# A change to a kernel

A Trainium2 kernel in raw Bass. Each change is traced through the code before it is run; then its result is given, and at the end why.

## The inputs

From the reference program:

~~~python
kernel_name = 'mk_conv_preact_d2_conv_nhwc16_8150a6'
_drawn_inputs = setup_inputs
def setup_inputs(seed: int = 0):
    np.random.seed(seed)
    _w = jnp.asarray
    def _rec_inputs():
        import jax
        import jax.numpy as jnp
        _gk = jax.random.key(seed)
        x = -7.109e-05 + 0.9999 * jax.random.normal(jax.random.fold_in(_gk, 1), (64, 256, 256, 16), jnp.float32)
        return x
    x = _rec_inputs()
    def _L0_conv_setup():
        import jax, jax.numpy as jnp
        import numpy as np
        from jax import lax
        N, H, W, C = (64, 256, 256, 16)
        O, K = (16, 3)
        key = jax.random.key(seed)
        k_in, k_u, k_v, k_w = jax.random.split(key, 4)
        u = jax.random.normal(k_u, (O, K), dtype=jnp.float32) * np.sqrt(2.0 / (O + K)).astype(np.float32)
        v = jax.random.normal(k_v, (O, K), dtype=jnp.float32) * np.sqrt(2.0 / (O + K)).astype(np.float32)
        w = jax.random.normal(k_w, (O, C), dtype=jnp.float32) * np.sqrt(2.0 / (O + C)).astype(np.float32)
        b = jnp.zeros((O,), dtype=jnp.float32)
        inputs = jax.random.normal(k_in, (N, H, W, C), dtype=jnp.float32)
        return {'inputs': inputs, 'u': u, 'v': v, 'w': w, 'b': b}
    _L0_conv_all = _L0_conv_setup()
    _L0_conv_in = {k: v for k, v in _L0_conv_all.items() if k in ('u', 'v', 'w', 'b', )}
    del _L0_conv_all
    def _L1_conv_setup():
        import jax, jax.numpy as jnp
        import numpy as np
        from jax import lax
        N, H, W, C = (64, 256, 256, 16)
        O, K = (16, 3)
        key = jax.random.key(seed)
        k_in, k_u, k_v, k_w = jax.random.split(key, 4)
        u = jax.random.normal(k_u, (O, K), dtype=jnp.float32) * np.sqrt(2.0 / (O + K)).astype(np.float32)
        v = jax.random.normal(k_v, (O, K), dtype=jnp.float32) * np.sqrt(2.0 / (O + K)).astype(np.float32)
        w = jax.random.normal(k_w, (O, C), dtype=jnp.float32) * np.sqrt(2.0 / (O + C)).astype(np.float32)
        b = jnp.zeros((O,), dtype=jnp.float32)
        inputs = jax.random.normal(k_in, (N, H, W, C), dtype=jnp.float32)
        return {'inputs': inputs, 'u': u, 'v': v, 'w': w, 'b': b}
    _L1_conv_all = _L1_conv_setup()
    _L1_conv_in = {k: v for k, v in _L1_conv_all.items() if k in ('u', 'v', 'w', 'b', )}
    del _L1_conv_all
    return {
        "x": x,
        "L0_conv_u": _L0_conv_in["u"],
        "L0_conv_v": _L0_conv_in["v"],
        "L0_conv_w": _L0_conv_in["w"],
        "L0_conv_b": _L0_conv_in["b"],
        "L1_conv_u": _L1_conv_in["u"],
        "L1_conv_v": _L1_conv_in["v"],
        "L1_conv_w": _L1_conv_in["w"],
        "L1_conv_b": _L1_conv_in["b"],
    }
def setup_inputs(seed=0):
    import zlib
    import numpy as np
    out = dict(_drawn_inputs(seed))
    spreads = {'L0_conv_b': (0.0, 0.1), 'L1_conv_b': (0.0, 0.1)}
    factors = {}
    for name, (base, spread) in spreads.items():
        noise = np.random.default_rng([zlib.crc32(name.encode()), seed]).standard_normal(out[name].shape)
        drawn = base * np.exp(spread * noise) if base else spread * noise
        out[name] = jnp.asarray(drawn.astype(out[name].dtype))
    for name, factor in factors.items():
        out[name] = (out[name] * factor).astype(out[name].dtype)
    return out
~~~

## The kernel

This version passes the check below.

~~~python
from contextlib import ExitStack
import numpy as np
import concourse.bass as bass
from concourse import mybir
IMAGES, H, W, C = 64, 256, 256, 16
P = 128
Q = 32
QUADS = 4
EPS = 1e-5
GN_GROUPS = 8
TAPS = 3
SIDES = 2
PAIRS = W // 2
SLOTS = PAIRS // QUADS
EACH = 8
ROUNDS = SLOTS // EACH
HQ = H // QUADS
HALVES = 2
HP = H + 2
HQP = HQ + 2
WIDE = EACH * HQ
ROW = W * C
BANK = 512
COUNT = H * W * 2
NTAP = SIDES * TAPS
FOLDS = 2 * ROUNDS - 1
FOLD = EACH // 2
PRM = Q * (1 + SIDES + TAPS) + 1
CST = Q * (SIDES + SIDES + 1) + 2
TURNS = HALVES * ROUNDS + 1
HALO0, HALO1 = 2 * (QUADS - 1), QUADS
ODDS_SUM, ODDS_PAD = 1, 2
EVENS_SUM = 2
HOOK_AFTER = 2
def freed(f):
    return slice(max(EACH * f - 1, 0), SLOTS if f == ROUNDS - 1 else EACH * (f + 1) - 1)
def freed_with(k):
    return next(f for f in range(ROUNDS) if k < freed(f).stop)
def round_of(y, p, f):
    before = ROUNDS * (2 * p - (p > 0)) if y == 0 else ROUNDS * (2 * p + 2 - (p == IMAGES - 1))
    return before + f
def small_products():
    order = [("sum", 0, 0)]
    for p in range(IMAGES + 1):
        if p < IMAGES:
            order.append(("bias", 0, p))
        if p:
            order.append(("bias", 1, p - 1))
        if p < IMAGES:
            order.append(("sum", 1, p))
        if p + 1 < IMAGES:
            order.append(("sum", 0, p + 1))
    return {key: n for n, key in enumerate(order)}
MINI = small_products()
def norms_before(y, p):
    return 2 * p + y
def squares_at(kind, p):
    if kind == "odds":
        return ROUNDS * (2 * p + 2) + (ROUNDS - 1 if p + 1 < IMAGES else 0)
    return ROUNDS * (2 * p + 1)
def build(nc, x, params, consts, out):
    fp32 = mybir.dt.float32
    ALU = mybir.AluOpType
    ACT = mybir.ActivationFunctionType
    AX = mybir.AxisListType
    x_rows = x.rearrange("n (g a) (q w) c -> n a g q (w c)", a=HALVES, q=QUADS)
    out_rows = out.rearrange("n (g a) (q w) c -> n a g q (w c)", a=HALVES, q=QUADS)
    with ExitStack() as ctx:
        def sb(name, shape):
            return ctx.enter_context(nc.sbuf_tensor(name, shape, fp32))
        def sem(name):
            return ctx.enter_context(nc.semaphore(name))
        raw = sb("raw", [P, HALVES, ROW])
        N0 = sb("evens", [P, PAIRS + 1, HQP])
        T1 = [sb(f"odds{i}", [P, SLOTS + 1, HP]) for i in range(2)]
        T2 = sb("result", [P, QUADS, EACH, HQ])
        pixels = sb("pixels", [P, HALVES, ROW])
        R = sb("relu", [P, QUADS, WIDE])
        fold = sb("fold", [P, QUADS, FOLD * HQ])
        junk = sb("junk", [P, QUADS, WIDE + HQ])
        par = [sb(f"parameters{y}", [P, PRM]) for y in range(2)]
        cst = sb("constants", [P, CST])
        w_plain = [sb("weights0", [P, (2 * NTAP + 2) * Q]), sb("weights1", [P, (NTAP + 1) * Q])]
        w0 = sb("scaled0", [P, (2 * NTAP + 2) * Q])
        w1 = [sb(f"scaled1{i}", [P, (NTAP + 1) * Q]) for i in range(2)]
        mixed = sb("mixed", [P, SIDES, Q])
        zeros = sb("zeros", [P, PAIRS + 1])
        acc = [sb(f"partial{y}", [P, ROUNDS]) for y in range(2)]
        acc_relu = sb("partial_relu", [P, ROUNDS])
        sums = [sb(f"sums{y}", [P, 2]) for y in range(2)]
        mom = [sb(f"moments{y}", [P, 2]) for y in range(2)]
        center = [mom[y][:, 0:1] for y in range(2)]
        small = [sb(f"small{y}", [P, 4]) for y in range(2)]
        scale = sb("scale", [P, 2])
        edge = sb("edge", [P, 1])
        bias = sb("bias", [P, 2])
        ps_y = ctx.enter_context(nc.psum_tensor("ps_y", [P, QUADS, BANK], fp32))
        ps_x = ctx.enter_context(nc.psum_tensor("ps_x", [P, QUADS, BANK], fp32))
        perm = cst[:, 0:SIDES * Q].rearrange("p (s m) -> p s m", s=SIDES)
        keep_side = cst[:, SIDES * Q:2 * SIDES * Q].rearrange("p (s m) -> p s m", s=SIDES)
        same_group = cst[:, 2 * SIDES * Q:(2 * SIDES + 1) * Q]
        keep = cst[:, CST - 2:CST - 1]
        drop = cst[:, CST - 1:CST]
        const_in = sem("const_in")
        zeros_set = sem("zeros_set")
        build_step = sem("build_step")
        image_in = [sem(f"image_in{a}") for a in range(HALVES)]
        image_out = [sem(f"image_out{a}") for a in range(HALVES)]
        turned_in = sem("turned_in")
        halo0 = sem("halo0")
        halo1 = sem("halo1")
        reduced0 = sem("reduced0")
        reduced1 = sem("reduced1")
        norm_step = sem("norm_step")
        rooted = sem("rooted")
        scaled0 = sem("scaled0")
        scaled1 = sem("scaled1")
        padded0 = sem("padded0")
        padded1 = sem("padded1")
        y_filled = sem("y_filled")
        x_filled = sem("x_filled")
        mini_filled = sem("mini_filled")
        mini_read = sem("mini_read")
        inverted = sem("inverted")
        added = sem("added")
        squared = sem("squared")
        relued = sem("relued")
        folded = sem("folded")
        turned_out = sem("turned_out")
        block = ctx.enter_context(nc.Block())
        @block.sync
        def _(sp):
            for y in range(2):
                sp.dma_start(par[y][:], params[y]).then_inc(const_in, 16)
            sp.dma_start(cst[:], consts).then_inc(const_in, 16)
            def load(p, f, a):
                if p >= IMAGES:
                    return
                if p:
                    sp.wait_ge(turned_in, TURNS * (p - 1) + (TURNS if f == ROUNDS - 1 else HALVES * (f + 1)))
                if ROUNDS * p + f:
                    sp.wait_ge(image_in[a], 16 * (ROUNDS * p + f))
                part = slice(Q * freed(f).start, Q * freed(f).stop)
                sp.dma_start(raw[:, a, :].rearrange("p (q y) -> p q y", q=QUADS)[:, :, part],
                             x_rows[p, a][:, :, part]).then_inc(image_in[a], 16)
            def store(p, f, a):
                if p < 0:
                    return
                sp.wait_ge(turned_out, HALVES * (ROUNDS * p + f) + a + 1)
                if ROUNDS * p + f:
                    sp.wait_ge(image_out[a], 16 * (ROUNDS * p + f))
                part = slice(Q * EACH * f, Q * EACH * (f + 1))
                sp.dma_start(out_rows[p, a][:, :, part],
                             pixels[:, a, :].rearrange("p (q y) -> p q y", q=QUADS)[:, :, part]
                             ).then_inc(image_out[a], 16)
            def pass_on(n, loaded, stored):
                if n:
                    sp.wait_ge(x_filled, n)
                load(*loaded)
                sp.wait_ge(y_filled, n + 1)
                store(*stored)
            for p in range(2):
                for f in range(ROUNDS):
                    for a in range(HALVES):
                        if p == 0 or f < ROUNDS - 1 or a == 0:
                            load(p, f, a)
            for p in range(IMAGES + 1):
                if p < IMAGES:
                    pass_on(round_of(0, p, 0), (p + 1, 3, 1), (p - 2, 1, 1))
                    pass_on(round_of(0, p, 1), (p + 2, 0, 0), (p - 2, 2, 0))
                    pass_on(round_of(0, p, 2), (p + 2, 0, 1), (p - 2, 2, 1))
                    pass_on(round_of(0, p, 3), (p + 2, 1, 0), (p - 2, 3, 0))
                else:
                    store(p - 2, 1, 1)
                    store(p - 2, 2, 0)
                    store(p - 2, 2, 1)
                    store(p - 2, 3, 0)
                if p:
                    pass_on(round_of(1, p - 1, 0), (p + 2, 1, 1), (p - 2, 3, 1))
                    pass_on(round_of(1, p - 1, 1), (p + 2, 2, 0), (p - 1, 0, 0))
                    pass_on(round_of(1, p - 1, 2), (p + 2, 2, 1), (p - 1, 0, 1))
                    pass_on(round_of(1, p - 1, 3), (p + 2, 3, 0), (p - 1, 1, 0))
                else:
                    load(p + 2, 1, 1)
                    load(p + 2, 2, 0)
                    load(p + 2, 2, 1)
                    load(p + 2, 3, 0)
            store(IMAGES - 1, 1, 1)
            for f in (2, 3):
                for a in range(HALVES):
                    store(IMAGES - 1, f, a)
            for a in range(HALVES):
                sp.wait_ge(image_out[a], 16 * ROUNDS * IMAGES)
        @block.gpsimd
        def _(pool):
            nc.gpsimd.memset(zeros[:], 0.0).then_inc(zeros_set, 1)
            def chunk(d):
                return N0[:, 1:1 + PAIRS, 1:1 + HQ].rearrange("p (q k) h -> p q k h", q=QUADS)[
                    :, :, FOLD * d:FOLD * (d + 1), :]
            def halo_of_evens(p):
                pool.wait_ge(turned_in, TURNS * (p + 1))
                pool.wait_ge(folded, FOLDS * (p + 1))
                for r in range(QUADS - 1):
                    above, below = slice(Q * r, Q * (r + 1)), slice(Q * (r + 1), Q * (r + 2))
                    if r:
                        pool.wait_ge(halo0, HALO0 * p + 2 * r)
                    nc.gpsimd.tensor_copy(N0[above, :, 1 + HQ], N0[below, :, 1]).then_inc(halo0, 1)
                    pool.wait_ge(halo0, HALO0 * p + 2 * r + 1)
                    nc.gpsimd.tensor_copy(N0[below, :, 0], N0[above, :, HQ]).then_inc(halo0, 1)
            def halo_of_odds(p):
                pool.wait_ge(added, round_of(0, p, 0) + 1)
                pool.wait_ge(halo0, HALO0 * (p + 1))
                t = T1[p % 2]
                for q in range(QUADS):
                    of = (q + 1) % QUADS
                    if q:
                        pool.wait_ge(halo1, HALO1 * p + q)
                    nc.gpsimd.tensor_copy(t[Q * q:Q * (q + 1), SLOTS, 1:1 + H],
                                          t[Q * of:Q * (of + 1), 0, 1:1 + H]).then_inc(halo1, 1)
            def folds(p):
                to = fold[:].rearrange("p q (k h) -> p q k h", h=HQ)
                for d in range(1, 2 * ROUNDS):
                    pool.wait_ge(turned_in, TURNS * p + HALVES * (freed_with(FOLD * d + FOLD - 1) + 1))
                    if d == 1:
                        if p:
                            pool.wait_ge(reduced0, p)
                            pool.wait_ge(halo1, HALO1 * p)
                    else:
                        pool.wait_ge(folded, FOLDS * p + d - 1)
                    nc.gpsimd.tensor_tensor(to, chunk(0) if d == 1 else to, chunk(d), ALU.add).then_inc(folded, 1)
            folds(0)
            halo_of_evens(0)
            for p in range(IMAGES):
                halo_of_odds(p)
                if p + 1 < IMAGES:
                    folds(p + 1)
                    halo_of_evens(p + 1)
        @block.tensor
        def _(pe):
            def group_sums(y, p):
                n = MINI["sum", y, p]
                pe.wait_ge(reduced1 if y else reduced0, p + 1)
                if n:
                    pe.wait_ge(mini_read, n)
                for q in range(QUADS):
                    for r in range(QUADS):
                        done = nc.tensor.matmul(ps_x[Q * q:Q * (q + 1), r, 0:2], same_group[Q * r:Q * (r + 1), :],
                                                sums[y][Q * r:Q * (r + 1), :], start=True, stop=True)
                done.then_inc(mini_filled, 1)
            def bias_product(y, p):
                n = MINI["bias", y, p]
                pe.wait_ge(scaled1 if y else scaled0, p + 1)
                pe.wait_ge(mini_read, n)
                weights = w1[p % 2] if y else w0
                for q in range(QUADS):
                    done = nc.tensor.matmul(ps_x[Q * q:Q * (q + 1), 0, 0:1],
                                            weights[0:Q, NTAP * Q:(NTAP + 1) * Q], center[y][0:Q, :],
                                            start=True, stop=True)
                done.then_inc(mini_filled, 1)
            def wrap_pair(t, side, i):
                at, part = NTAP + 2 + t, slice(0, Q)
                for r in range(QUADS):
                    rows = slice(Q * r, Q * (r + 1))
                    done = nc.tensor.matmul(ps_y[part, r, 0:HQ], w0[rows, at * Q:(at + 1) * Q],
                                            N0[rows, side, i:i + HQ],
                                            start=False, stop=False, skip_group_check=True)
                if t == 1:
                    for r in range(QUADS):
                        rows = slice(Q * r, Q * (r + 1))
                        done = nc.tensor.matmul(ps_y[part, r, 0:HQ], w0[rows, (NTAP + 1) * Q:(NTAP + 2) * Q],
                                                center[0][rows, :].to_broadcast([Q, HQ]),
                                                start=False, stop=False, skip_group_check=True)
                return done
            def conv0(p, f):
                n = round_of(0, p, f)
                if n:
                    pe.wait_ge(relued, n)
                if f == 0:
                    pe.wait_ge(scaled0, p + 1)
                    pe.wait_ge(padded0, p + 1)
                    pe.wait_ge(halo0, HALO0 * (p + 1))
                for t in range(NTAP):
                    side, i = t // TAPS, t % TAPS
                    for q in range(QUADS):
                        for r in range(QUADS):
                            k = SLOTS * q + EACH * f + side
                            rows, part = slice(Q * r, Q * (r + 1)), slice(Q * q, Q * (q + 1))
                            if f or q:
                                done = nc.tensor.matmul(ps_y[part, r, :], w0[rows, t * Q:(t + 1) * Q],
                                                        N0[rows, k:k + EACH, i:i + HQ],
                                                        start=(t == 0), stop=(t == NTAP - 1))
                            else:
                                nc.tensor.matmul(ps_y[part, r, HQ:WIDE], w0[rows, t * Q:(t + 1) * Q],
                                                 N0[rows, k + 1:k + EACH, i:i + HQ],
                                                 start=(t == 0), stop=False, skip_group_check=True)
                    if f == 0:
                        done = wrap_pair(t, side, i)
                    if t == HOOK_AFTER and f == 0:
                        if n:
                            pe.wait_ge(added, n)
                        bias_product(0, p)
                done.then_inc(y_filled, 1)
                if n:
                    pe.wait_ge(added, n)
                if f == 0:
                    pe.wait_ge(mini_read, MINI["bias", 0, p] + 1)
                for side in range(SIDES):
                    for q in range(QUADS):
                        for r in range(QUADS):
                            k = SLOTS * q + EACH * f + side
                            done = nc.tensor.matmul(ps_x[Q * q:Q * (q + 1), r, :], perm[Q * r:Q * (r + 1), side, :],
                                                    N0[Q * r:Q * (r + 1), k:k + EACH, 1:1 + HQ],
                                                    start=(side == 0), stop=(side == SIDES - 1))
                done.then_inc(x_filled, 1)
            def conv1(p, f):
                n = round_of(1, p, f)
                t1 = T1[p % 2]
                pe.wait_ge(relued, n)
                if f == 0:
                    pe.wait_ge(scaled1, p + 1)
                    pe.wait_ge(padded1, p + 1)
                    pe.wait_ge(added, round_of(0, p, ROUNDS - 1) + 1)
                    pe.wait_ge(halo1, HALO1 * (p + 1))
                last_mini = -1
                for t in range(NTAP):
                    side, i = t // TAPS, t % TAPS
                    for r in range(QUADS):
                        for q in range(QUADS):
                            k = EACH * f + side
                            done = nc.tensor.matmul(ps_y[Q * r:Q * (r + 1), q, :],
                                                    w1[p % 2][Q * q:Q * (q + 1), t * Q:(t + 1) * Q],
                                                    t1[Q * q:Q * (q + 1), k:k + EACH, HQ * r + i:HQ * (r + 1) + i],
                                                    start=(t == 0), stop=(t == NTAP - 1))
                    if t == HOOK_AFTER:
                        if f == 0:
                            pe.wait_ge(added, n)
                            bias_product(1, p)
                            last_mini = MINI["bias", 1, p]
                        if f == ODDS_SUM and p + 1 < IMAGES:
                            pe.wait_ge(added, n)
                            group_sums(1, p + 1)
                            last_mini = MINI["sum", 1, p + 1]
                        if f == EVENS_SUM and p + 2 < IMAGES:
                            pe.wait_ge(added, n)
                            group_sums(0, p + 2)
                            last_mini = MINI["sum", 0, p + 2]
                done.then_inc(y_filled, 1)
                pe.wait_ge(added, n)
                if last_mini >= 0:
                    pe.wait_ge(mini_read, last_mini + 1)
                for side in range(SIDES):
                    for r in range(QUADS):
                        for q in range(QUADS):
                            k = EACH * f + side
                            done = nc.tensor.matmul(ps_x[Q * r:Q * (r + 1), q, :], perm[Q * q:Q * (q + 1), side, :],
                                                    t1[Q * q:Q * (q + 1), k:k + EACH,
                                                       1 + HQ * r:1 + HQ * (r + 1)],
                                                    start=(side == 0), stop=(side == SIDES - 1))
                done.then_inc(x_filled, 1)
            pe.wait_ge(const_in, 16 * 3)
            group_sums(0, 0)
            for p in range(IMAGES + 1):
                if p < IMAGES:
                    for f in range(ROUNDS):
                        conv0(p, f)
                if p:
                    for f in range(ROUNDS):
                        conv1(p - 1, f)
                else:
                    pe.wait_ge(added, ROUNDS)
                    group_sums(1, 0)
                    group_sums(0, 1)
        @block.scalar
        def _(act):
            squares = [0]
            def root(y, p):
                act.wait_ge(inverted, norms_before(y, p) + 1)
                nc.scalar.activation(small[y][:, 1:2], small[y][:, 0:1], ACT.Sqrt).then_inc(rooted, 1)
            def square(source, into, to):
                if squares[0]:
                    act.wait_ge(squared, squares[0])
                nc.scalar.activation(into, source, ACT.Square, accum_out=to).then_inc(squared, 1)
                squares[0] += 1
            def stats_of_evens(p, f):
                act.wait_ge(turned_in, TURNS * p + HALVES * (f + 1))
                pairs = freed(f)
                chunk = N0[:, 1:1 + PAIRS, 1:1 + HQ].rearrange("p (q k) h -> p q k h", q=QUADS)[:, :, pairs, :]
                into = junk[:].rearrange("p q (k h) -> p q k h", h=HQ)[:, :, 0:pairs.stop - pairs.start, :]
                square(chunk, into, acc[0][:, f:f + 1])
            def stats_of_odds(p, f):
                act.wait_ge(added, round_of(0, p, f) + 1)
                square(T1[p % 2][:, EACH * f:EACH * (f + 1), 1:1 + H],
                       junk[:].rearrange("p q x -> p (q x)")[:, 0:EACH * H].rearrange("p (k h) -> p k h", h=H),
                       acc[1][:, f:f + 1])
            def relu(y, p, f):
                n = round_of(y, p, f)
                if f == 0:
                    act.wait_ge(mini_read, MINI["bias", y, p] + 1)
                act.wait_ge(y_filled, n + 1)
                if n:
                    act.wait_ge(added, n)
                if y == 0:
                    ins = nc.scalar.activation(R[:], ps_y[:], ACT.Relu, bias=bias[:, 0:1],
                                               accum_out=acc_relu[:, f:f + 1])
                else:
                    ins = nc.scalar.activation(R[:], ps_y[:], ACT.Relu, bias=bias[:, 1:2])
                ins.then_inc(relued, 1)
            def pad_evens(p):
                act.wait_ge(scaled0, p + 1)
                if p:
                    act.wait_ge(x_filled, round_of(0, p - 1, ROUNDS - 1) + 1)
                for part, row in ((slice(0, Q), 0), (slice(P - Q, P), HQP - 1)):
                    ins = nc.scalar.activation(N0[part, :, row], zeros[part, :], ACT.Identity,
                                               bias=center[0][part, :])
                ins.then_inc(padded0, 1)
            def pad_odds(p):
                act.wait_ge(scaled1, p + 1)
                act.wait_ge(halo1, HALO1 * (p + 1))
                t = T1[p % 2]
                nc.scalar.activation(t[:, :, 0:HP:H + 1],
                                     zeros[:, 0:2 * (SLOTS + 1)].rearrange("p (k a) -> p k a", a=2),
                                     ACT.Identity, bias=center[1])
                for part, k in ((slice(0, Q), 0), (slice(P - Q, P), SLOTS)):
                    ins = nc.scalar.activation(t[part, k, 1:1 + H], t[part, k, 1:1 + H], ACT.Identity,
                                               scale=keep[part, :], bias=edge[part, :])
                ins.then_inc(padded1, 1)
            act.wait_ge(const_in, 16 * 3)
            act.wait_ge(zeros_set, 1)
            for f in range(ROUNDS):
                stats_of_evens(0, f)
            root(0, 0)
            pad_evens(0)
            for p in range(IMAGES + 1):
                for f in range(ROUNDS):
                    if p == IMAGES:
                        break
                    relu(0, p, f)
                    if f and p + 1 < IMAGES:
                        stats_of_evens(p + 1, f - 1)
                    stats_of_odds(p, f)
                for f in range(ROUNDS):
                    if p:
                        relu(1, p - 1, f)
                    if f == 0 and p + 1 < IMAGES:
                        stats_of_evens(p + 1, ROUNDS - 1)
                    if f == ODDS_SUM and p < IMAGES:
                        root(1, p)
                    if f == EVENS_SUM and p + 1 < IMAGES:
                        root(0, p + 1)
                    if f == ODDS_PAD and p < IMAGES:
                        pad_odds(p)
                    if f == EVENS_SUM and p + 1 < IMAGES:
                        pad_evens(p + 1)
        @block.vector
        def _(dve):
            built = [0]
            def make(instruction):
                built[0] += 1
                instruction.then_inc(build_step, 1)
                dve.wait_ge(build_step, built[0])
            def weights(y):
                wt = par[y][:, 0:Q]
                u = par[y][:, Q:Q * (1 + SIDES)].rearrange("p (s m) -> p s m", s=SIDES)
                v = par[y][:, Q * (1 + SIDES):Q * (1 + SIDES + TAPS)].rearrange("p (i m) -> p i m", i=TAPS)
                taps = w_plain[y][:, 0:NTAP * Q].rearrange("p (t m) -> p t m", m=Q)
                whole = w_plain[y][:, NTAP * Q:(NTAP + 1) * Q]
                make(nc.vector.tensor_tensor(mixed[:], u, wt.unsqueeze(1).to_broadcast([P, SIDES, Q]), ALU.mult))
                for s in range(SIDES):
                    make(nc.vector.tensor_tensor(taps[:, s * TAPS:(s + 1) * TAPS, :], v,
                                                 mixed[:, s, :].unsqueeze(1).to_broadcast([P, TAPS, Q]), ALU.mult))
                make(nc.vector.tensor_reduce(whole, taps.rearrange("p t m -> p m t"), AX.X, ALU.add))
                if y == 0:
                    pad = w_plain[y][:, (NTAP + 1) * Q:(NTAP + 2) * Q]
                    ends = w_plain[y][:, (NTAP + 2) * Q:].rearrange("p (t m) -> p t m", m=Q)
                    for s in range(SIDES):
                        make(nc.vector.tensor_tensor(
                            ends[:, s * TAPS:(s + 1) * TAPS, :], taps[:, s * TAPS:(s + 1) * TAPS, :],
                            keep_side[:, s, :].unsqueeze(1).to_broadcast([P, TAPS, Q]), ALU.mult))
                    make(nc.vector.tensor_reduce(pad, ends.rearrange("p t m -> p m t"), AX.X, ALU.add))
                    make(nc.vector.tensor_tensor(pad, whole, pad, ALU.subtract))
            def turn_in(p, f):
                if p:
                    dve.wait_ge(x_filled, round_of(0, p - 1, f) + 1)
                turned = N0[:, :, 1:1 + HQ].rearrange("p k (g a) -> p a k g", a=HALVES)
                for a in range(HALVES):
                    dve.wait_ge(image_in[a], 16 * (ROUNDS * p + f + 1))
                    pixels_in = raw[:, a, :].rearrange("p (q k x) -> p q k x", q=QUADS, x=Q)
                    nc.vector.transpose(
                        turned[:, a, 1:1 + PAIRS, :].rearrange("p (q k) g -> p q k g", q=QUADS)[:, :, freed(f), :],
                        pixels_in[:, :, freed(f), :]).then_inc(turned_in, 1)
                if f == ROUNDS - 1:
                    nc.vector.transpose(turned[:, :, 0, :], raw[:, :, ROW - Q:ROW]).then_inc(turned_in, 1)
            def add(y, p, f):
                n = round_of(y, p, f)
                dve.wait_ge(relued, n + 1)
                dve.wait_ge(x_filled, n + 1)
                if y:
                    if ROUNDS * p + f:
                        dve.wait_ge(turned_out, HALVES * (ROUNDS * p + f))
                    nc.vector.tensor_tensor(T2[:].rearrange("p q k h -> p q (k h)"), ps_x[:], R[:],
                                            ALU.add).then_inc(added, 1)
                else:
                    nc.vector.tensor_tensor(
                        T1[p % 2][:, EACH * f:EACH * (f + 1), 1:1 + H].rearrange("p k (r h) -> p r k h", h=HQ),
                        ps_x[:].rearrange("p r (k h) -> p r k h", h=HQ), R[:].rearrange("p r (k h) -> p r k h", h=HQ),
                        ALU.add).then_inc(added, 1)
            def turn_out(p, f):
                dve.wait_ge(added, round_of(1, p, f) + 1)
                result = T2[:].rearrange("p q k (g a) -> p a (q k) g", a=HALVES)
                for a in range(HALVES):
                    if p:
                        dve.wait_ge(image_out[a], 16 * (ROUNDS * (p - 1) + f + 1))
                    to = pixels[:, a, :].rearrange("p (q k x) -> p q k x", q=QUADS, x=Q)
                    nc.vector.transpose(to[:, :, EACH * f:EACH * (f + 1), :],
                                        result[:, a, :, :].rearrange("p (q k) g -> p q k g", q=QUADS)
                                        ).then_inc(turned_out, 1)
            steps = [0]
            def step(instruction):
                steps[0] += 1
                instruction.then_inc(norm_step, 1)
                dve.wait_ge(norm_step, steps[0])
            def reduce_partials(y, p):
                if y == 0:
                    dve.wait_ge(folded, FOLDS * (p + 1))
                    dve.wait_ge(squared, squares_at("evens", p))
                    nc.vector.tensor_reduce(sums[0][:, 0:1], fold[:], AX.XY, ALU.add)
                    nc.vector.tensor_reduce(sums[0][:, 1:2], acc[0][:], AX.X, ALU.add).then_inc(reduced0, 1)
                    return
                dve.wait_ge(squared, squares_at("odds", p))
                step(nc.vector.tensor_reduce(sums[1][:, 0:1], acc_relu[:], AX.X, ALU.add))
                step(nc.vector.tensor_tensor(sums[1][:, 0:1], sums[1][:, 0:1], sums[0][:, 0:1], ALU.add))
                nc.vector.tensor_reduce(sums[1][:, 1:2], acc[1][:], AX.X, ALU.add).then_inc(reduced1, 1)
            def variance(y, p):
                n = MINI["sum", y, p]
                dve.wait_ge(mini_filled, n + 1)
                nc.vector.tensor_reduce(mom[y][:], ps_x[:, :, 0:2].rearrange("p r a -> p a r"), AX.X,
                                        ALU.add).then_inc(mini_read, 1)
                dve.wait_ge(mini_read, n + 1)
                step(nc.vector.tensor_tensor(small[y][:, 2:3], mom[y][:, 0:1], mom[y][:, 0:1], ALU.mult))
                step(nc.vector.tensor_scalar(small[y][:, 3:4], mom[y][:, 1:2], small[y][:, 2:3], EPS,
                                             ALU.subtract, ALU.add))
                nc.vector.reciprocal(small[y][:, 0:1], small[y][:, 3:4]).then_inc(inverted, 1)
            def scale_weights(y, p):
                dve.wait_ge(rooted, norms_before(y, p) + 1)
                one = scale[:, y:y + 1]
                step(nc.vector.tensor_scalar(small[y][:, 2:3], small[y][:, 1:2], small[y][:, 1:2],
                                             small[y][:, 3:4], ALU.mult, ALU.mult))
                step(nc.vector.tensor_scalar(small[y][:, 2:3], small[y][:, 2:3], -0.5, 1.5, ALU.mult, ALU.add))
                step(nc.vector.tensor_tensor(one, small[y][:, 2:3], small[y][:, 1:2], ALU.mult))
                if y:
                    nc.vector.tensor_tensor(edge[:], center[1], drop, ALU.mult)
                    nc.vector.tensor_scalar(w1[p % 2][:], w_plain[1][:], one, None, ALU.mult).then_inc(scaled1, 1)
                else:
                    nc.vector.tensor_scalar(w0[:], w_plain[0][:], one, None, ALU.mult).then_inc(scaled0, 1)
            def take_bias(y, p):
                dve.wait_ge(mini_filled, MINI["bias", y, p] + 1)
                nc.vector.tensor_tensor(bias[:, y:y + 1], par[y][:, PRM - 1:PRM], ps_x[:, 0, 0:1],
                                        ALU.subtract).then_inc(mini_read, 1)
            dve.wait_ge(const_in, 16 * 3)
            for y in range(2):
                weights(y)
            for f in range(ROUNDS):
                turn_in(0, f)
            reduce_partials(0, 0)
            variance(0, 0)
            scale_weights(0, 0)
            for p in range(IMAGES + 1):
                if p < IMAGES:
                    for f in range(ROUNDS):
                        if f == 0:
                            take_bias(0, p)
                        add(0, p, f)
                        if p + 1 < IMAGES:
                            turn_in(p + 1, f)
                for f in range(ROUNDS):
                    if p and f == 0:
                        take_bias(1, p - 1)
                    if p < IMAGES and f == ODDS_SUM:
                        variance(1, p)
                    if p + 1 < IMAGES and f == EVENS_SUM:
                        variance(0, p + 1)
                    if p:
                        add(1, p - 1, f)
                    if p < IMAGES and f == ODDS_SUM:
                        scale_weights(1, p)
                    if p + 1 < IMAGES and f == EVENS_SUM:
                        scale_weights(0, p + 1)
                    if p:
                        turn_out(p - 1, f)
                    if p < IMAGES and f == ODDS_SUM - 1:
                        reduce_partials(1, p)
                    if p + 1 < IMAGES and f == EVENS_SUM - 1:
                        reduce_partials(0, p + 1)
def constants():
    part, col = np.arange(P), np.arange(Q)
    a_in, c_in = part[:, None] % Q // C, part[:, None] % C
    a_out, c_out = col[None, :] // C, col[None, :] % C
    perm = np.stack([(c_in == c_out) & (a_in == 1 - s) & (a_out == s) for s in range(SIDES)], 1)
    keep_side = np.stack([np.broadcast_to(a_out == s, (P, Q)) for s in range(SIDES)], 1)
    per = C // GN_GROUPS
    group = (c_in // per == c_out // per) / COUNT
    quad, a = part // Q, part % Q // C
    drop = ((quad == 0) & (a == 0)) | ((quad == QUADS - 1) & (a == 1))
    return np.concatenate([perm.reshape(P, -1), keep_side.reshape(P, -1), group, ~drop[:, None], drop[:, None]],
                          axis=1).astype(np.float32)
def layer_params(u, v, w, b):
    part, col = np.arange(P), np.arange(Q)
    a_in, c_in = part[:, None] % Q // C, part[:, None] % C
    a_out, l = np.broadcast_to(col[None, :] // C, (P, Q)), np.broadcast_to(col[None, :] % C, (P, Q))
    sides = []
    for s in range(SIDES):
        j = a_in - a_out + 2 * s
        sides.append(np.where((j >= 0) & (j < TAPS), u[l, np.clip(j, 0, TAPS - 1)], 0))
    rows = [v[l, i] for i in range(TAPS)]
    return np.concatenate([w[l, c_in], *sides, *rows, b[part % C][:, None]], axis=1).astype(np.float32)
def kernel(x, L0_conv_u, L0_conv_v, L0_conv_w, L0_conv_b, L1_conv_u, L1_conv_v, L1_conv_w, L1_conv_b):
    import concourse.bacc as bacc
    from concourse.bass_utils import run_bass_kernel_spmd
    layers = [[np.asarray(a) for a in q] for q in (
        (L0_conv_u, L0_conv_v, L0_conv_w, L0_conv_b), (L1_conv_u, L1_conv_v, L1_conv_w, L1_conv_b))]
    arrays = {"x": np.ascontiguousarray(x),
              "params": np.ascontiguousarray(np.stack([layer_params(*q) for q in layers])),
              "consts": np.ascontiguousarray(constants())}
    nc = bacc.Bacc("TRN2", target_bir_lowering=False, num_devices=1, dynamic_dma_scratch_size=1024)
    aps = {n: nc.dram_tensor("in_" + n, a.shape, mybir.dt.from_np(a.dtype), kind="ExternalInput").ap()
           for n, a in arrays.items()}
    out = nc.dram_tensor("out", (IMAGES, H, W, C), mybir.dt.float32, kind="ExternalOutput").ap()
    build(nc, aps["x"], aps["params"], aps["consts"], out)
    result = run_bass_kernel_spmd(nc, [{"in_" + n: a for n, a in arrays.items()}], core_ids=[0])
    return result.results[0]["out"]
~~~

## The check

Each version is built for the chip and then run in the instruction-level simulator with its race detector on. The run must end, and the outputs must be finite and agree with the reference within bounds. A version can fail by a data race, a semaphore race, a deadlock, NaN or inf, wrong values, a read of memory that it has not written, or a refusal by the build. The simulator fills memory that was never written with NaN and refuses most reads of bytes that still belong to an earlier tile.

## Change 1, to the kernel above

~~~diff
--- before.py
+++ after.py
@@ -27,7 +27,7 @@
 FOLD = EACH // 2
 PRM = Q * (1 + SIDES + TAPS) + 1
 CST = Q * (SIDES + SIDES + 1) + 2
-TURNS = HALVES * ROUNDS + 1
+TURNS = HALVES * ROUNDS + 4
 HALO0, HALO1 = 2 * (QUADS - 1), QUADS
 ODDS_SUM, ODDS_PAD = 1, 2
 EVENS_SUM = 2
@@ -36,6 +36,8 @@
     return slice(max(EACH * f - 1, 0), SLOTS if f == ROUNDS - 1 else EACH * (f + 1) - 1)
 def freed_with(k):
     return next(f for f in range(ROUNDS) if k < freed(f).stop)
+def turned_by(p, f):
+    return TURNS * p + (TURNS if f == ROUNDS - 1 else HALVES * (f + 1) + 1)
 def round_of(y, p, f):
     before = ROUNDS * (2 * p - (p > 0)) if y == 0 else ROUNDS * (2 * p + 2 - (p == IMAGES - 1))
     return before + f
@@ -71,7 +73,7 @@
         def sem(name):
             return ctx.enter_context(nc.semaphore(name))
         raw = sb("raw", [P, HALVES, ROW])
-        N0 = sb("evens", [P, PAIRS + 1, HQP])
+        N0 = sb("evens", [P, PAIRS + 2, HQP])
         T1 = [sb(f"odds{i}", [P, SLOTS + 1, HP]) for i in range(2)]
         T2 = sb("result", [P, QUADS, EACH, HQ])
         pixels = sb("pixels", [P, HALVES, ROW])
@@ -80,11 +82,13 @@
         junk = sb("junk", [P, QUADS, WIDE + HQ])
         par = [sb(f"parameters{y}", [P, PRM]) for y in range(2)]
         cst = sb("constants", [P, CST])
-        w_plain = [sb("weights0", [P, (2 * NTAP + 2) * Q]), sb("weights1", [P, (NTAP + 1) * Q])]
-        w0 = sb("scaled0", [P, (2 * NTAP + 2) * Q])
+        w_plain = [sb("weights0", [P, (NTAP + TAPS + 2) * Q]), sb("weights1", [P, (NTAP + 1) * Q])]
+        w0 = sb("scaled0", [P, (NTAP + TAPS + 2) * Q])
         w1 = [sb(f"scaled1{i}", [P, (NTAP + 1) * Q]) for i in range(2)]
         mixed = sb("mixed", [P, SIDES, Q])
-        zeros = sb("zeros", [P, PAIRS + 1])
+        cut = sb("cut", [P, TAPS * Q])
+        ends = sb("ends", [P, HALVES, 2, C])
+        zeros = sb("zeros", [P, PAIRS + 2])
         acc = [sb(f"partial{y}", [P, ROUNDS]) for y in range(2)]
         acc_relu = sb("partial_relu", [P, ROUNDS])
         sums = [sb(f"sums{y}", [P, 2]) for y in range(2)]
@@ -97,7 +101,7 @@
         ps_y = ctx.enter_context(nc.psum_tensor("ps_y", [P, QUADS, BANK], fp32))
         ps_x = ctx.enter_context(nc.psum_tensor("ps_x", [P, QUADS, BANK], fp32))
         perm = cst[:, 0:SIDES * Q].rearrange("p (s m) -> p s m", s=SIDES)
-        keep_side = cst[:, SIDES * Q:2 * SIDES * Q].rearrange("p (s m) -> p s m", s=SIDES)
+        drop_side = cst[:, SIDES * Q:2 * SIDES * Q].rearrange("p (s m) -> p s m", s=SIDES)
         same_group = cst[:, 2 * SIDES * Q:(2 * SIDES + 1) * Q]
         keep = cst[:, CST - 2:CST - 1]
         drop = cst[:, CST - 1:CST]
@@ -137,7 +141,7 @@
                 if p >= IMAGES:
                     return
                 if p:
-                    sp.wait_ge(turned_in, TURNS * (p - 1) + (TURNS if f == ROUNDS - 1 else HALVES * (f + 1)))
+                    sp.wait_ge(turned_in, turned_by(p - 1, f))
                 if ROUNDS * p + f:
                     sp.wait_ge(image_in[a], 16 * (ROUNDS * p + f))
                 part = slice(Q * freed(f).start, Q * freed(f).stop)
@@ -220,7 +224,7 @@
             def folds(p):
                 to = fold[:].rearrange("p q (k h) -> p q k h", h=HQ)
                 for d in range(1, 2 * ROUNDS):
-                    pool.wait_ge(turned_in, TURNS * p + HALVES * (freed_with(FOLD * d + FOLD - 1) + 1))
+                    pool.wait_ge(turned_in, turned_by(p, freed_with(FOLD * d + FOLD - 1)))
                     if d == 1:
                         if p:
                             pool.wait_ge(reduced0, p)
@@ -257,20 +261,13 @@
                                             weights[0:Q, NTAP * Q:(NTAP + 1) * Q], center[y][0:Q, :],
                                             start=True, stop=True)
                 done.then_inc(mini_filled, 1)
-            def wrap_pair(t, side, i):
-                at, part = NTAP + 2 + t, slice(0, Q)
+            def wrap_pair(t):
                 for r in range(QUADS):
                     rows = slice(Q * r, Q * (r + 1))
-                    done = nc.tensor.matmul(ps_y[part, r, 0:HQ], w0[rows, at * Q:(at + 1) * Q],
-                                            N0[rows, side, i:i + HQ],
-                                            start=False, stop=False, skip_group_check=True)
-                if t == 1:
-                    for r in range(QUADS):
-                        rows = slice(Q * r, Q * (r + 1))
-                        done = nc.tensor.matmul(ps_y[part, r, 0:HQ], w0[rows, (NTAP + 1) * Q:(NTAP + 2) * Q],
-                                                center[0][rows, :].to_broadcast([Q, HQ]),
-                                                start=False, stop=False, skip_group_check=True)
-                return done
+                    at = NTAP + 2 + t if t < TAPS else NTAP + 1
+                    source = N0[rows, PAIRS + 1, t:t + HQ] if t < TAPS else center[0][rows, :].to_broadcast([Q, HQ])
+                    nc.tensor.matmul(ps_y[0:Q, r, 0:HQ], w0[rows, at * Q:(at + 1) * Q], source,
+                                     start=False, stop=False, skip_group_check=True)
             def conv0(p, f):
                 n = round_of(0, p, f)
                 if n:
@@ -285,16 +282,11 @@
                         for r in range(QUADS):
                             k = SLOTS * q + EACH * f + side
                             rows, part = slice(Q * r, Q * (r + 1)), slice(Q * q, Q * (q + 1))
-                            if f or q:
-                                done = nc.tensor.matmul(ps_y[part, r, :], w0[rows, t * Q:(t + 1) * Q],
-                                                        N0[rows, k:k + EACH, i:i + HQ],
-                                                        start=(t == 0), stop=(t == NTAP - 1))
-                            else:
-                                nc.tensor.matmul(ps_y[part, r, HQ:WIDE], w0[rows, t * Q:(t + 1) * Q],
-                                                 N0[rows, k + 1:k + EACH, i:i + HQ],
-                                                 start=(t == 0), stop=False, skip_group_check=True)
-                    if f == 0:
-                        done = wrap_pair(t, side, i)
+                            done = nc.tensor.matmul(ps_y[part, r, :], w0[rows, t * Q:(t + 1) * Q],
+                                                    N0[rows, k:k + EACH, i:i + HQ], start=(t == 0),
+                                                    stop=(t == NTAP - 1), skip_group_check=True)
+                    if f == 0 and t < TAPS + 1:
+                        wrap_pair(t)
                     if t == HOOK_AFTER and f == 0:
                         if n:
                             pe.wait_ge(added, n)
@@ -382,7 +374,7 @@
                 nc.scalar.activation(into, source, ACT.Square, accum_out=to).then_inc(squared, 1)
                 squares[0] += 1
             def stats_of_evens(p, f):
-                act.wait_ge(turned_in, TURNS * p + HALVES * (f + 1))
+                act.wait_ge(turned_in, turned_by(p, f))
                 pairs = freed(f)
                 chunk = N0[:, 1:1 + PAIRS, 1:1 + HQ].rearrange("p (q k) h -> p q k h", q=QUADS)[:, :, pairs, :]
                 into = junk[:].rearrange("p q (k h) -> p q k h", h=HQ)[:, :, 0:pairs.stop - pairs.start, :]
@@ -472,24 +464,36 @@
                 if y == 0:
                     pad = w_plain[y][:, (NTAP + 1) * Q:(NTAP + 2) * Q]
                     ends = w_plain[y][:, (NTAP + 2) * Q:].rearrange("p (t m) -> p t m", m=Q)
-                    for s in range(SIDES):
-                        make(nc.vector.tensor_tensor(
-                            ends[:, s * TAPS:(s + 1) * TAPS, :], taps[:, s * TAPS:(s + 1) * TAPS, :],
-                            keep_side[:, s, :].unsqueeze(1).to_broadcast([P, TAPS, Q]), ALU.mult))
+                    far = cut[:].rearrange("p (t m) -> p t m", m=Q)
+                    make(nc.vector.tensor_tensor(
+                        ends, taps[:, 0:TAPS, :], drop_side[:, 0, :].unsqueeze(1).to_broadcast([P, TAPS, Q]), ALU.mult))
+                    make(nc.vector.tensor_tensor(
+                        far, taps[:, TAPS:NTAP, :], drop_side[:, 1, :].unsqueeze(1).to_broadcast([P, TAPS, Q]),
+                        ALU.mult))
+                    make(nc.vector.tensor_tensor(ends, ends, far, ALU.add))
                     make(nc.vector.tensor_reduce(pad, ends.rearrange("p t m -> p m t"), AX.X, ALU.add))
-                    make(nc.vector.tensor_tensor(pad, whole, pad, ALU.subtract))
+                    make(nc.vector.tensor_scalar(ends, ends, -1.0, None, ALU.mult))
             def turn_in(p, f):
                 if p:
                     dve.wait_ge(x_filled, round_of(0, p - 1, f) + 1)
                 turned = N0[:, :, 1:1 + HQ].rearrange("p k (g a) -> p a k g", a=HALVES)
                 for a in range(HALVES):
                     dve.wait_ge(image_in[a], 16 * (ROUNDS * p + f + 1))
+                if f == 0:
+                    if p:
+                        dve.wait_ge(turned_in, TURNS * p)
+                    nc.vector.tensor_copy(ends[:, :, 0, :], raw[:, :, 0:C]).then_inc(turned_in, 1)
+                for a in range(HALVES):
                     pixels_in = raw[:, a, :].rearrange("p (q k x) -> p q k x", q=QUADS, x=Q)
                     nc.vector.transpose(
                         turned[:, a, 1:1 + PAIRS, :].rearrange("p (q k) g -> p q k g", q=QUADS)[:, :, freed(f), :],
                         pixels_in[:, :, freed(f), :]).then_inc(turned_in, 1)
                 if f == ROUNDS - 1:
                     nc.vector.transpose(turned[:, :, 0, :], raw[:, :, ROW - Q:ROW]).then_inc(turned_in, 1)
+                    nc.vector.tensor_copy(ends[:, :, 1, :], raw[:, :, ROW - C:ROW]).then_inc(turned_in, 1)
+                    dve.wait_ge(turned_in, TURNS * (p + 1) - 1)
+                    nc.vector.transpose(turned[:, :, PAIRS + 1, :],
+                                        ends[:].rearrange("p a w c -> p a (w c)")).then_inc(turned_in, 1)
             def add(y, p, f):
                 n = round_of(y, p, f)
                 dve.wait_ge(relued, n + 1)
@@ -575,8 +579,12 @@
                 for f in range(ROUNDS):
                     if p and f == 0:
                         take_bias(1, p - 1)
+                    if p < IMAGES and f == ODDS_SUM - 1:
+                        reduce_partials(1, p)
                     if p < IMAGES and f == ODDS_SUM:
                         variance(1, p)
+                    if p + 1 < IMAGES and f == EVENS_SUM - 1:
+                        reduce_partials(0, p + 1)
                     if p + 1 < IMAGES and f == EVENS_SUM:
                         variance(0, p + 1)
                     if p:
@@ -587,21 +595,17 @@
                         scale_weights(0, p + 1)
                     if p:
                         turn_out(p - 1, f)
-                    if p < IMAGES and f == ODDS_SUM - 1:
-                        reduce_partials(1, p)
-                    if p + 1 < IMAGES and f == EVENS_SUM - 1:
-                        reduce_partials(0, p + 1)
 def constants():
     part, col = np.arange(P), np.arange(Q)
     a_in, c_in = part[:, None] % Q // C, part[:, None] % C
     a_out, c_out = col[None, :] // C, col[None, :] % C
     perm = np.stack([(c_in == c_out) & (a_in == 1 - s) & (a_out == s) for s in range(SIDES)], 1)
-    keep_side = np.stack([np.broadcast_to(a_out == s, (P, Q)) for s in range(SIDES)], 1)
+    drop_side = np.stack([np.broadcast_to(a_out == 1 - s, (P, Q)) for s in range(SIDES)], 1)
     per = C // GN_GROUPS
     group = (c_in // per == c_out // per) / COUNT
     quad, a = part // Q, part % Q // C
     drop = ((quad == 0) & (a == 0)) | ((quad == QUADS - 1) & (a == 1))
-    return np.concatenate([perm.reshape(P, -1), keep_side.reshape(P, -1), group, ~drop[:, None], drop[:, None]],
+    return np.concatenate([perm.reshape(P, -1), drop_side.reshape(P, -1), group, ~drop[:, None], drop[:, None]],
                           axis=1).astype(np.float32)
 def layer_params(u, v, w, b):
     part, col = np.arange(P), np.arange(Q)
~~~

### Trace

1. Hunks in order.
- `TURNS` 9 to 12; new `turned_by` (semaphore `turned_in`).
- `N0` gains slot 129; `w_plain[0]` and `w0` shrink from 14·Q to 11·Q; new `cut` [128,96], `ends` [128,2,2,16]; `zeros` 130 wide.
- `keep_side` becomes `drop_side`.
- `load`, `folds`, `stats_of_evens` wait on `turned_by`.
- `wrap_pair` becomes a correction into `ps_y[0:Q, r, 0:HQ]`, 4 taps.
- `conv0` writes the whole bank for all q; `done` now comes from the main matmul.
- `weights(0)` builds 3 negated correction taps and `pad`.
- `turn_in` adds two copies into `ends` and one transpose into slot 129.
- `reduce_partials` moves to the front of its DVE trip.
- `constants` flips the side mask.

2. Counts on `turned_in`. Per image: f=0 gives copy (1) and transposes (2, 3); f=1 gives 4, 5; f=2 gives 6, 7; f=3 gives 8, 9, slot 0 (10), copy (11), slot 129 (12). `turned_by` gives 3, 5, 7, 12, and for p=1 15, 17, 19, 24. For p=63 the last is 768. `halo_of_evens` waits `TURNS * (p + 1)` = 12(p+1). All counts agree with the increments.

3. `ends`. The outer name, from `build`, is what `turn_in` sees; the `ends` inside `weights` is local to that function. `ends[:, :, 0, :]` is written at f=0, `ends[:, :, 1, :]` at f=3. The transpose reads both after `dve.wait_ge(turned_in, TURNS * (p + 1) - 1)` = 11, which counts both copies. Can the next image's f=0 copy overwrite before the transpose completes? `dve.wait_ge(turned_in, TURNS * p)` closes it. The next f=3 copy follows that same wait on the DVE queue.

4. `raw` reads. `raw[:, :, 0:C]` is q=0, k=0, inside `freed(0)` = 0..6, loaded by `load(p, 0, a)`; both `image_in` waits now precede the copy. The reload waits `turned_by(p-1, 0)` = count 3, which includes the copy. `raw[:, :, ROW - C:ROW]` is k=31 in `freed(3)` = 23..31, reloaded after count 12. Both are covered.

5. Slot 129 of `N0`. It is read only by `wrap_pair` in `conv0(p, 0)`, which waits `halo0` ≥ 6(p+1), behind `turned_in` ≥ 12(p+1). Its rows 0 and 65 come from the halos and `pad_evens`, which use `N0[part, :, row]` over all 130 slots; `zeros` is 130 wide to match. The rewrite in `turn_in(p+1, 3)` waits `x_filled` ≥ `round_of(0, p, 3) + 1`, far past round 0. The transpose is [128,2,32] to [128,2,32], the same shape as the slot 0 transpose.

6. Arithmetic. Slot 0 holds pixels 254 (a=0), 255 (a=1); slot 1 holds 0, 1; slot 129 holds 0, 255. With `j = a_in - a_out + 2 * s`, column a_out=0 sees 254, 255 (side 0), 0 (side 1, a_in=0); column a_out=1 sees 255 (side 0, a_in=1), 0, 1. `perm` makes a_out=0 pixel 255 and a_out=1 pixel 0. The wrong terms are side 1 with a_out=0 (nonzero only at a_in=0, pixel 0) and side 0 with a_out=1 (only a_in=1, pixel 255). `drop_side[s]` is a_out = 1−s, picking exactly these, and slot 129 has pixel 0 at a_in=0 and 255 at a_in=1. Negated taps cancel them. `pad` is reduced before negation, so it is the sum of dropped taps, equal to the old `whole − kept`. Indices: taps at 8, 9, 10 of 11 blocks, `pad` at 7, used at t=3. The values match up to rounding.

7. PSUM accumulation. At t=0 the q=0 matmul writes `ps_y[0:32, r, :]` with `start=True`, and `wrap_pair(0)` follows with `start=False`. The Trainium skill, "PSUM — Partial Sum Buffer", states that a first matmul clears bits only in the quadrants it writes, and that matmuls complete in program order. So q=1..3 leave quadrant 0 set and the corrections add. `y_filled` sits on the last t=5 matmul, after every correction. Row tile r keeps bank r as before.

8. SBUF in bytes per partition: raw 32768, N0 34320, T1 68112, T2 8192, pixels 32768, R 8192, fold 4096, junk 9216, par 1544, cst 648, w_plain 2304, w0 1408, w1 1792, mixed 256, cut 384, ends 256, zeros 520, small items about 150. The total is about 206,930. With 1 KiB of scratch off 224 KiB, over 20 KiB is spare; net growth is about 140 bytes.

9. Does the moved `reduce_partials(1, p)` deadlock? It now precedes `add(1, p-1, 0)`. It waits `squared` ≥ `squares_at("odds", p)` = 8p+11. ACT issues 4 squares first, then 7 in the first loop of p=0 (11), then `stats_of_evens(1, 3)` (12). For p=1 the value is 19, again the end of the first loop, needing only `add(0, p, 3)` and `turn_in(p+1, 2)`, already issued. For p=63 it is 512 = 8·63+4+4. No cycle.

10. `reduce_partials(0, p+1)` now precedes `add(1, p-1, 1)`. It waits `squared` ≥ 8p+12, the square issued after `relu(1, p-1, 0)`, which needs `conv1(p-1, 0)` only. `folded` ≥ 7(p+2) needs `turn_in(p+1, 3)`, `reduced0` ≥ p+1 and `halo1`, all earlier. It is satisfiable.

11. `sums[0]` hazards. `reduce_partials(0, p+1)` overwrites `sums[0]`. The DVE read in `reduce_partials(1, p)` is a `step`, waited. The PE read by `group_sums(0, p)` is closed by `variance(0, p)` waiting on `mini_filled`, one image earlier. The read of `sums[0][:, 0:1]` by `reduce_partials(1, p)` follows its unsignalled write; the next instruction signals `reduced0`, and `variance(0, p)` waits through PE on it. `sums[1]` is last read by `group_sums(1, p-1)`, closed by `variance(1, p-1)`. `acc_relu[:, 3]` is covered by `add(0, p, 3)` waiting `relued`. Later overwrites of `acc`, `acc_relu` and `fold` only gain slack from earlier reads.

12. Neighbours after the move. `add(1, p-1, f+1)` writes `T2` after `dve.wait_ge(turned_out, HALVES * (ROUNDS * p + f))`, so it did not rely on the removed block. `take_bias` then `reduce_partials(1)` share no bytes. PE's `group_sums(1, p+1)` still waits `added` and `mini_read`.

13. Semaphore ambiguity. `turned_in` has one incrementing engine, in queue order, and each wait lands on a fixed count. `reduced0` and `reduced1` keep one increment per image, each no later than before and after the previous image's PE wait. `cut` is written by `make` before it is read, and `ends` in `w_plain` likewise.

14. Weighing. No step led to a failure. The riskiest new access is the transpose reading `ends` right after the copy on the same engine, closed by `dve.wait_ge(turned_in, TURNS * (p + 1) - 1)`; next is the added correction after a full-bank start, closed by per-quadrant clearing. The forecast is a pass.

Verdict before the run: it passes the check (chance of passing: 85 in 100).

### Result

The version passed the check. It also gave the right result on a Trainium2 chip.

## Why change 1 passed

A near version failed with a data race:

~~~text
RaceCondition: Single-core race (core 0)
READ(raw) without proper synchronization with prior op WRITE(raw) that updates image_in0 to 80, but this READ only waited on image_in0 >= 64. The prior op is SDMA packets on HWDGE queue of SP (qSPDynamicHW) engines 0,1,2,3,4,5,6,7,8,9,10,11,12,13,14,15 (#11 on engine 0).
Prior Instruction I-71 :  SP DMACopy wait:S[image_in0]>=64 out=[dt.float32@raw_set:[[8192, 128], [1024, 4], [1, 224]]] in=[dt.float32@in_x_set+1048576:[[8192, 128], [1024, 4], [1, 224]]] queue=qSPDynamicHW mode=Copy oob_is_err=True cce_op=AluOpType.bypass single_packet=False ant_dge_precooked=True  update:S[image_in0]+=16
[cut]
~~~

From that version to this one (the hunks that bear on the fault; 2 others are left out):

~~~diff
--- before.py
+++ after.py
@@ -28,5 +28,5 @@
 PRM = Q * (1 + SIDES + TAPS) + 1
 CST = Q * (SIDES + SIDES + 1) + 2
-TURNS = HALVES * ROUNDS + 2
+TURNS = HALVES * ROUNDS + 4
 HALO0, HALO1 = 2 * (QUADS - 1), QUADS
 ODDS_SUM, ODDS_PAD = 1, 2
@@ -37,4 +37,6 @@
 def freed_with(k):
     return next(f for f in range(ROUNDS) if k < freed(f).stop)
+def turned_by(p, f):
+    return TURNS * p + (TURNS if f == ROUNDS - 1 else HALVES * (f + 1) + 1)
 def round_of(y, p, f):
     before = ROUNDS * (2 * p - (p > 0)) if y == 0 else ROUNDS * (2 * p + 2 - (p == IMAGES - 1))
@@ -86,4 +88,5 @@
         mixed = sb("mixed", [P, SIDES, Q])
         cut = sb("cut", [P, TAPS * Q])
+        ends = sb("ends", [P, HALVES, 2, C])
         zeros = sb("zeros", [P, PAIRS + 2])
         acc = [sb(f"partial{y}", [P, ROUNDS]) for y in range(2)]
@@ -139,5 +142,5 @@
                     return
                 if p:
-                    sp.wait_ge(turned_in, TURNS * (p - 1) + (TURNS if f == ROUNDS - 1 else HALVES * (f + 1)))
+                    sp.wait_ge(turned_in, turned_by(p - 1, f))
                 if ROUNDS * p + f:
                     sp.wait_ge(image_in[a], 16 * (ROUNDS * p + f))
@@ -477,4 +480,9 @@
                 for a in range(HALVES):
                     dve.wait_ge(image_in[a], 16 * (ROUNDS * p + f + 1))
+                if f == 0:
+                    if p:
+                        dve.wait_ge(turned_in, TURNS * p)
+                    nc.vector.tensor_copy(ends[:, :, 0, :], raw[:, :, 0:C]).then_inc(turned_in, 1)
+                for a in range(HALVES):
                     pixels_in = raw[:, a, :].rearrange("p (q k x) -> p q k x", q=QUADS, x=Q)
                     nc.vector.transpose(
@@ -483,6 +491,8 @@
                 if f == ROUNDS - 1:
                     nc.vector.transpose(turned[:, :, 0, :], raw[:, :, ROW - Q:ROW]).then_inc(turned_in, 1)
-                    ends = raw[:].rearrange("p a (w c) -> p a w c", c=C)[:, :, 0:W:W - 1, :]
-                    nc.vector.transpose(turned[:, :, PAIRS + 1, :], ends).then_inc(turned_in, 1)
+                    nc.vector.tensor_copy(ends[:, :, 1, :], raw[:, :, ROW - C:ROW]).then_inc(turned_in, 1)
+                    dve.wait_ge(turned_in, TURNS * (p + 1) - 1)
+                    nc.vector.transpose(turned[:, :, PAIRS + 1, :],
+                                        ends[:].rearrange("p a w c -> p a (w c)")).then_inc(turned_in, 1)
             def add(y, p, f):
                 n = round_of(y, p, f)
~~~

The exposed place is pixel 0 of `raw`, which slot `PAIRS + 1` of `N0` needs beside pixel 255. Pixel 0 lies in `freed(0)`, so the next image's first load overwrites it once round 0 is counted on `turned_in`. The rule comes from the code and the message: every read of an image's bytes in `raw` must be counted in the value that their reload waits for.

The near version read `[:, :, 0:W:W - 1, :]` of `raw` at `f == ROUNDS - 1`, while `load(1, 0, 0)` waited only for `turned_in` ≥ 2. I-71 is that load: 224 = 7·32 elements per quarter, source offset 1048576 = image 1, `image_in0` from 64 to 80. The read waited on `image_in0 >= 64`, the wait of `turn_in(0, 3)`. Its instruction is cut from the message, but that transpose is the only read in `turn_in(0, 3)` that touches `freed(0)`: the others read `freed(3)` and `raw[:, :, ROW - Q:ROW]`. On a chip it could take image 1's pixel 0 (not run).

This version saves the pixel early with `tensor_copy(ends[:, :, 0, :], raw[:, :, 0:C])` at `f == 0`, and the reload waits for `turned_by(p - 1, f)` = 3 for image 1, which counts the copy and both transposes. The last transpose reads only `ends`, after `dve.wait_ge(turned_in, TURNS * (p + 1) - 1)`.

The trace in hindsight. Step 4 decided it: the reload's count of 3 includes the copy of `raw[:, :, 0:C]`. Step 14 ranked the `ends` transpose riskiest; the near run points to this reload.

Step 5, "read only by `wrap_pair`", is false: `halo_of_evens` reads `N0[below, :, 1]` and `N0[above, :, HQ]` over all 130 slots, behind `turned_in` ≥ 12(p+1).

Step 10, "needs `conv1(p-1, 0)` only", is false: `relu` also waits on `mini_read` from `take_bias(1, p - 1)` and on `added`, both raised earlier on VectorE.

Step 1, "moves to the front of its DVE trip", is false as worded: `reduce_partials(1, p)` follows `take_bias(1, p - 1)` and `reduce_partials(0, p + 1)` follows `variance(1, p)`; both move from the end of the trip to just ahead of `add`.

Step 8 guessed how `dynamic_dma_scratch_size=1024` is charged; the build settles that the buffers fit. The chip result confirms the accumulation argued in step 7.

To carry over. When a change adds a read of a staging buffer that is reloaded piece by piece, find which piece holds those bytes and check that the semaphore value awaited by that piece's reload counts the new read.
